# A change to a kernel

A Trainium2 kernel in raw Bass. Each change is traced through the code before it is run; then its result is given, and at the end why.

## The inputs

From the reference program:

~~~python
kernel_name = 'mk_metaformer_d2_conv_nchw128_r2_36a2cf'
~~~

The reference program's inputs, by name, type and shape:

~~~text
x: float32 [4, 64, 128, 128]
L0_conv_s_ll: float32 [64]
L0_conv_s_lh: float32 [64]
L0_conv_s_hl: float32 [64]
L0_conv_s_hh: float32 [64]
L0_conv_w1: float32 [64, 256]
L0_conv_b1: float32 [64]
L0_conv_w2: float32 [256, 64]
L0_conv_b2: float32 [256]
L0_ffn_gate_w: float32 [32, 64]
L0_ffn_gate_b: float32 [32]
L0_ffn_weight1: float32 [32, 65, 256]
L0_ffn_weight2: float32 [32, 257, 64]
L1_conv_w_ud: float32 [64, 64, 9]
L1_conv_w_du: float32 [64, 64, 9]
L1_conv_w_lr: float32 [64, 64, 9]
L1_conv_w_rl: float32 [64, 64, 9]
L1_ffn_router_w: float32 [64, 8]
L1_ffn_router_b: float32 [8]
L1_ffn_expert_w: float32 [8, 64, 64]
L1_ffn_expert_b: float32 [8, 64]
~~~

## The kernel

This version passes the check below. Parts that the changes do not touch are left out, as marked.

~~~python
import numpy as np
import concourse.bass as bass
from concourse import mybir
from contextlib import ExitStack
F32 = mybir.dt.float32
F32R = mybir.dt.float32r
BF16 = mybir.dt.bfloat16
U32 = mybir.dt.uint32
ACT = mybir.ActivationFunctionType
ALU = mybir.AluOpType
AXX = mybir.AxisListType.X
P = 128
B, C, H, W = 4, 64, 128, 128
HP, WP = H // 2, W // 2
JR = 4
N = JR * W
# ... lines 17 to 19 left out
TOK = HP * W
E0, HID, K0 = 32, 256, 8
# ... lines 22 to 24 left out
TAPS = 9
ND = 5
PAD = 8
# ... lines 28 to 33 left out
def wait(engine, sem, count):
    if not isinstance(count, int) or count > 0:
        engine.wait_ge(sem, count)
def settle(engine, sem):
    engine.sem_inc(sem, 1)
def pipelined(engine, step, total, unroll, lag, tail=0, head=1):
# ... lines 40 to 50 left out
class Chain:
    def __init__(self, engine, sem, base=0, count=0):
        self.engine, self.sem, self.base, self.count = engine, sem, base, count
    def __call__(self, instruction):
        self.count += 1
        instruction.then_inc(self.sem, 1)
        self.engine.wait_ge(self.sem, self.base + self.count)
def bcast(ap, axis, count):
    out = ap.unsqueeze(axis)
    shape = list(out.shape)
    shape[axis] = count
    return out.to_broadcast(shape)
class Mem:
# ... lines 64 to 69 left out
    def ps(self, name, shape=(P, 512), dt=F32):
# ... lines 71 to 79 left out
TILES = N // P
TW = P + G2
def load_mixture(sp, g, a):
    def load(dst, src):
        sp.dma_start(dst, src, allow_slow_non_contiguous=True).then_inc(g.mix_loaded, 16)
# ... lines 85 to 90 left out
class Views:
    def __init__(self, tensor, at):
        self.tensor, self.at = tensor, at
    def take(self, *shape, parts=P):
# ... lines 95 to 101 left out
        sizes = {c: s for c, s in zip(names, shape)}
        return v.rearrange(f"p ({' '.join(names)}) -> p {' '.join(names)}", **sizes)
def x_chunk(a, c, t):
    src = a["x"].rearrange("b c (j t) w -> b t c j w", t=2)
    return src[c % B, t][:, c // B * JR:c // B * JR + JR, :]
def setup_block0(nc, g, a):
    with ExitStack() as ctx:
# ... lines 109 to 118 left out
        psT = m.ps("psT")
        psG = m.ps("psG")
        psB = m.ps("psB")
        loaded, ident_ready, const_ready = m.sem("loaded"), m.sem("ident"), m.sem("const")
# ... lines 123 to 129 left out
        with nc.Block() as block:
            @block.sync
            def _(sp):
                def load(dst, src, sem):
                    sp.dma_start(dst, src, allow_slow_non_contiguous=True).then_inc(sem, 16)
# ... lines 135 to 148 left out
            def _(pool):
                pool.memset(g.ident, 0.0).then_inc(ident_ready, 1)
                pool.wait_ge(ident_ready, 1)
                pool.affine_select(out=g.ident, in_=g.ident, compare_op=ALU.not_equal, fill=1.0,
                                   base=0, pattern=[[-1, P]], channel_multiplier=1).then_inc(ident_ready, 1)
            @block.vector
            def _(dve):
# ... lines 156 to 163 left out
                dve.memset(g.E[:, TOK:TOK + PAD], SENTINEL)
                dve.memset(sg[0:C], 1.0)
                dve.memset(sg[C:P], -1.0)
                for q in range(4):
                    part = slice(q * E0, q * E0 + E0)
                    dve.memset(g.hpc[part], float(P * (q % 2)))
                    for p in range(2):
                        dve.memset(g.base[part, p:p + 1], float((2 * p + q // 2) * 2 * TOK + q % 2))
                for i in range(K0):
                    last = dve.memset(g.thr[:, i:i + 1], float(K0 - i))
                link(last)
                dve.wait_ge(ident_ready, 2)
                for q in range(4):
                    dve.tensor_copy(g.swapm[:, q * E0:q * E0 + E0], g.ident[:, (q ^ 1) * E0:(q ^ 1) * E0 + E0])
                for b2 in range(2):
                    dve.tensor_tensor(g.sel64[:, b2 * E0:b2 * E0 + E0],
                                      g.ident[:, 2 * b2 * E0:2 * b2 * E0 + E0],
                                      g.ident[:, (2 * b2 + 1) * E0:(2 * b2 + 2) * E0], ALU.add)
                dve.tensor_copy(g.sele[0:E0], bcast(g.ident[0:E0, 0:E0], 1, 4))
                dve.tensor_tensor(g.Cm[:], g.ident, g.J[:], ALU.subtract).then_inc(const_ready, 1)
                dve.wait_ge(loaded, 16 * NL)
                dve.wait_ge(s_loaded, 16 * NS)
                dve.scalar_tensor_tensor(tmp[:, 0], w2n[:, 1], sg[:], w2n[:, 0], ALU.mult, ALU.add)
                link(dve.scalar_tensor_tensor(tmp[:, 1], w2n[:, 3], sg[:], w2n[:, 2], ALU.mult, ALU.add))
                dve.tensor_tensor(tmp[:, 2], tmp[:, 0], tmp[:, 1], ALU.add)
                link(dve.tensor_tensor(tmp[:, 3], tmp[:, 0], tmp[:, 1], ALU.subtract))
                dve.tensor_scalar(g.b2c[:], tmp[:, 2:4, C], 0.5, None, ALU.mult)
                dve.tensor_scalar(bcomb[:], bcast(tmp[:, 2:4, 0:C], 2, 2), 0.5, None, ALU.mult).then_inc(rec_ready, 1)
# ... lines 192 to 197 left out
                link(dve.tensor_scalar(es[:], es[:], 0.5, None, ALU.mult))
                dve.tensor_tensor(es[:, 1:2], es[:, 1:2], sg[:], ALU.mult)
                link(dve.tensor_tensor(es[:, 3:4], es[:, 3:4], sg[:], ALU.mult))
                T = psT[:, 0:4 * C].rearrange("p (j o) -> p j o", j=4)
                dve.tensor_scalar(tmp[:, 0, 0:C], T[:, 0], es[:, 0:1], None, ALU.mult)
                link(dve.tensor_scalar(tmp[:, 1, 0:C], T[:, 2], es[:, 2:3], None, ALU.mult))
                dve.scalar_tensor_tensor(tmp[:, 2, 0:C], T[:, 1], es[:, 1:2], tmp[:, 0, 0:C], ALU.mult, ALU.add)
                link(dve.scalar_tensor_tensor(tmp[:, 3, 0:C], T[:, 3], es[:, 3:4], tmp[:, 1, 0:C],
                                              ALU.mult, ALU.add))
                dve.tensor_tensor(g.Alow[:, 0], tmp[:, 2, 0:C], tmp[:, 3, 0:C], ALU.add)
                link(dve.tensor_tensor(g.Alow[:, 1], tmp[:, 2, 0:C], tmp[:, 3, 0:C], ALU.subtract))
# ... lines 209 to 213 left out
            def _(act):
# ... lines 215 to 222 left out
                act.activation(es[:], s4[:], ACT.Exp).then_inc(exp_ready, 1)
            @block.tensor
            def _(pe):
                pe.wait_ge(ident_ready, 2)
                pe.wait_ge(loaded, 16 * NL)
                for j in range(4):
                    pe.transpose(psT[:, j * C:j * C + C], w1n[:, j].rearrange("o h c -> o (h c)"), g.ident[0:C, 0:C])
                pe.transpose(psG[:, 0:E0], gwn[:].rearrange("e h c -> e (h c)"), g.ident[0:E0, 0:E0]).then_inc(turned, 1)
                pe.wait_ge(rec_ready, 1)
                for v in range(2):
                    last = pe.transpose(psB[:, v * P:v * P + P], bcomb[:, v].rearrange("p r c -> p (r c)"), g.ident)
# ... lines 234 to 238 left out
def wavelet_mixer(nc, g, a):
    LAG = 5
    PAIRS = CHUNKS // 2
    with ExitStack() as ctx:
        m = Mem(nc, ctx, "wm")
        xc = [m.ps("xc0"), m.ps("xc1")]
        va, rec, tc, tt, lg, tv = (m.ps(n) for n in ("va", "rec", "tc", "tt", "lg", "tv"))
# ... lines 246 to 250 left out
        s.update(zip(("trstd", "glog"), g.scan_sems[1][4:6]))
        exact_ready = m.sem("exact")
        xh, xl = ([m.sb(f"{n}{i}", [P, N], F32R) for i in range(2)] for n in ("xh", "xl"))
        sq_hi, sq_lo, Jr, Cmr = m.sb("sqh", [P, N], F32R), m.sb("sql", [P, N], F32R), g.Jr, m.sb("Cmr", [P, P], F32R)
# ... lines 255 to 261 left out
        with nc.Block() as block:
# ... lines 263 to 302 left out
            def _(pe):
# ... lines 304 to 314 left out
                def low(c):
# ... lines 316 to 319 left out
                    for v in range(2):
                        last = pe.matmul(tv[v * C:v * C + C, 0:N // 2], g.Alow[:, v], nv[:, v], start=True, stop=True)
# ... lines 322 to 339 left out
                def turn(c):
                    wait(pe, s["tcopied"], c)
                    for j in range(JR):
                        last = pe.transpose(tt[:, j * P:j * P + P], buf(c)[:, j * W:j * W + W], g.ident)
                    last.then_inc(s["tturned"], 1)
                def restore(c):
                    wait(pe, s["low_s"], c + 1)
                    wait(pe, s["x1"], c)
                    for v in range(2):
                        last = pe.matmul(rec[:, v * (N // 2):(v + 1) * (N // 2)], g.Brec[:, v], lowS[c % 2],
# ... lines 350 to 367 left out
            def _(act):
# ... lines 369 to 373 left out
                def log_of_variance(c):
                    wait(act, s["var"], c + 1)
                    wait(act, s["normed"], c - 1)
                    act.activation(rr[c % 2], va[:], ACT.Ln, bias=g.eps[:, 0:1]).then_inc(s["lnv"], 1)
                def rstd(c):
                    act.wait_ge(s["lnv"], c + 1)
                    act.activation(rr[c % 2], rr[c % 2], ACT.Exp, scale=-0.5).then_inc(s["rstd"], 1)
                def copy_low(c):
# ... lines 382 to 385 left out
                    act.activation(lowS[c % 2], tv[:, 0:N // 2], ACT.Identity, bias=g.b1[:]).then_inc(s["low_s"], 1)
                def token_rstd(pair):
                    wait(act, s["tvar"], 2 * pair + 2)
                    wait(act, s["glog"], pair)
                    act.activation(trs, tv[:], ACT.Ln, bias=g.eps[:, 1:2]).then_inc(s["tln"], 1)
                    act.wait_ge(s["tln"], pair + 1)
                    act.activation(trs, trs, ACT.Exp, scale=-0.5).then_inc(s["trstd"], 1)
# ... lines 393 to 410 left out
            def _(pool):
                def low_of_square(c):
                    wait(pool, s["high"], c + 1)
                    pool.tensor_tensor(sq_lo[:], sq[c % 2], sq_hi[:].bitcast(F32), ALU.subtract).then_inc(s["parts"], 1)
                def low_of_x(c):
                    wait(pool, s["xhigh"], c + 1)
                    wait(pool, s["centred"], c - 1)
                    pool.tensor_tensor(xl[c % 2][:], buf(c), xh[c % 2][:].bitcast(F32), ALU.subtract
# ... lines 419 to 427 left out
            def _(dve):
# ... lines 429 to 433 left out
                def add_restored(c):
                    wait(dve, s["rec"], c + 1)
                    xv = buf(c).rearrange("p (q v) -> p v q", v=2)
                    for v in range(2):
                        last = dve.scalar_tensor_tensor(xv[:, v], rec[:, v * (N // 2):(v + 1) * (N // 2)],
# ... lines 439 to 444 left out
                def normalise(c):
                    wait(dve, s["rstd"], c + 1)
                    wait(dve, s["low"], c - 1)
                    dve.tensor_tensor(nn[c % 2], xc[c % 2][:], rr[c % 2], ALU.mult).then_inc(s["normed"], 1)
# ... lines 449 to 452 left out
                def scale_logits(pair):
# ... lines 454 to 456 left out
                    at = p * (TOK + PAD) + k * N
                    dve.tensor_tensor(g.E[:, at:at + N], lg[:], trs, ALU.mult).then_inc(s["glog"], 1)
                def block_top(pair):
                    k, p = divmod(pair, B // 2)
                    at = p * (TOK + PAD) + k * N
                    wait(dve, s["glog"], pair + 1)
                    dve.max(out=g.cand[:, p, k * K0:k * K0 + K0], in_=g.E[:, at:at + N])
                for c in range(2):
                    high_of_x(c)
                for c in range(CHUNKS + LAG + 1):
                    if now(c - 3):
                        add_restored(c - 3)
                    if now(c):
                        high_of_square(c)
                    if now(c + 2):
                        high_of_x(c + 2)
                    if now(c - 5) and c % 2 == 0:
                        scale_logits((c - 5) // 2)
                    if c >= 7 and c % 2 == 1:
                        block_top((c - 7) // 2)
                    if now(c - 1):
                        normalise(c - 1)
                    if now(c - 3):
                        copy_tokens(c - 3)
W_NAMES = ("w_ud", "w_du", "w_lr", "w_rl")
def tap_blocks(t, pi):
    Tv = t.rearrange("p (d po c) -> p d po c", d=ND, po=2)
    rows = slice(pi * C, pi * C + C)
    if pi == 0:
        return [(Tv[rows, 0:5, 0, :], 0, 5), (Tv[rows, 1:5, 1, :], 1, 4)]
    return [(Tv[rows, 0:4, 0, :], 1, 4), (Tv[rows, 0:5, 1, :], 0, 5)]
def tap_pieces(t, taps_of):
    for pi in range(2):
        for dst, t0, taps in tap_blocks(t, pi):
            yield dst, taps_of[pi * C:pi * C + C, t0:t0 + 2 * taps - 1:2, :]
def load_taps(sp, g, a, i, wn):
    for h in range(2):
        sp.dma_start(wn[:, h], a[W_NAMES[i]].rearrange("o c t -> o (c t)")).then_inc(g.taps_loaded, 16)
def turn_taps(pe, g, i, wn, unit, out):
    pe.wait_ge(g.taps_loaded, 32 * (i + 1) if i < 2 else 32 * len(W_NAMES))
    wv = wn.rearrange("o h (c t) -> o t (h c)", t=TAPS)
    for t in range(TAPS):
        last = pe.transpose(out[:, t * C:t * C + C], wv[:, t], unit)
    last.then_inc(g.taps_turned, 1)
def copy_taps(dve, g, i, turned, at):
    dst, src = list(tap_pieces(g.T[i][:], turned[:, 0:TAPS * C].rearrange("p (t c) -> p t c", t=TAPS)))[at]
# ... lines 503 to 508 stand in the diff
        v.take(P), v.take(2 * E0), v.take(4, E0), v.take(1), v.take(K0), v.take(2))
    g.small_at = v.at
# ... lines 511 to 517 stand in the diff
        ex = Views(g.X, 0).take(2 * TOK + PAD)
        v = Views(g.X, g.small_at)
        gath, xcg = v.take(2, K0, C), v.take(2, K0, C)
        sqg = gath
        mx, own, oth = v.take(2, 8), v.take(2, 17), v.take(2, 17)
        mg, nb, zt, rz = v.take(2), v.take(2), v.take(2), v.take(2)
        oT = v.take(2, 2, 2, E0)
        v.at -= 4 * K0 * K0
        cmp1, cmp2 = v.take(2, K0, K0), v.take(2, K0, K0)
        cnt, chosen, lst, lst2, wgt = (v.take(2, K0) for _ in range(5))
        jf = v.take(2, K0)
        mean, var, pooled = v.take(2, K0), v.take(2, K0), v.take(2, C)
        rzm = v.take(2, 2)
        hid = g.W1[:, 0:ROUNDS, :]
        hT = g.W1[:, 16:16 + ROUNDS, :].rearrange("p e h -> p (e h)").rearrange(
            "p (t r x) -> p t r x", t=2, r=ROUNDS)
        outS = gath.rearrange("p a k c -> p (a k c)")[:, 0:N]
        idx = m.sb("idx", [P, 2, K0], U32)
        jdx = m.sb("jdx", [P, 2, K0], U32)
        rows = m.sb("rows", [P, 2, K0], U32)
        pT = m.sb("pT", [P, E0, 32])
        warm = m.sb("warm", [P, 1])
        wn, wf = m.sb("wn", [C, 2, C * TAPS]), m.sb("wf", [P, TAPS, C])
        psw, psp, pst, pso = (m.ps(n) for n in ("psw", "psp", "pst", "pso"))
        psh = m.ps("psh", (P, ROUNDS * HID))
        chain, swap_ready, swapped, biased, exped, packed, swapped2, rows_ready, gathered = (
            m.sem(n) for n in ("chain", "swr", "sw", "nb", "exp", "pk", "sw2", "rows", "gath"))
        indexed, vln, vexp, pooled_r, poolT, pT_r, hid_r, hT_r, out_r, oT_r, outT_r, done = (
            m.sem(n) for n in ("mi", "vln", "vexp", "pool", "poolT", "pT", "hid", "hT", "out", "oT", "outT", "dn"))
        hid_s, hid_t, removed, padded_r, shared, mixed, scales_r, out_s = g.setup_sems[2:10]
        taps_copied, taps_lo, cleared = m.sem("tcp"), m.sem("tlo"), m.sem("clr")
        pair_of = [g.E[:, 0:TOK], g.E[:, TOK + PAD:2 * TOK + PAD]]
        rest_of = [g.E[:, 0:TOK + PAD], g.E[:, TOK:2 * TOK + PAD]]
        data_of = [ex[:, 0:TOK], ex[:, TOK + PAD:2 * TOK + PAD]]
        padded = [ex[:, 0:TOK + PAD], ex[:, TOK:2 * TOK + PAD]]
        with nc.Block() as block:
            @block.sync
            def _(sp):
                load_taps(sp, g, a, 0, wn)
                for sem in g.scan_sems[1][4:6] + g.xin[0:B]:
# ... lines 558 to 562 left out
            def _(dve):
# ... lines 564 to 572 left out
                link(dve.tensor_scalar(nb, mg, g.gate_b[:], -1.0, ALU.add, ALU.mult))
                dve.tensor_scalar(nb, nb, g.gate_b[:], None, ALU.add).then_inc(biased, 1)
                for p in range(2):
                    dve.max_index(out=idx[:, p], in_max=mx[:, p], in_values=pair_of[p]).then_inc(indexed, 1)
                    dve.wait_ge(indexed, p + 1)
                    dve.tensor_single_scalar(jdx[:, p], idx[:, p], 7, ALU.logical_shift_right)
                    link(dve.tensor_copy(own[:, p, K0:2 * K0], idx[:, p]))
                    dve.tensor_scalar(rows[:, p], own[:, p, K0:2 * K0], 2.0, base[:, p:p + 1],
                                      ALU.mult, ALU.add).then_inc(rows_ready, 1)
                link(dve.tensor_copy(jf, jdx[:]))
                link(dve.scalar_tensor_tensor(jf, jf, float(P), own[:, :, K0:2 * K0], ALU.mult, ALU.add))
                dve.wait_ge(exped, 4)
                dve.tensor_scalar(own[:, :, K0:2 * K0], jf, hpc, None, ALU.add).then_inc(packed, 1)
                dve.wait_ge(packed, 1)
                dve.wait_ge(swapped2, 1)
                link(dve.tensor_copy(oth, psw[:, 64:98].rearrange("p (a b) -> p a b", a=2)))
                shape = [P, 2, K0, K0]
                mine = [own[:, :, i * K0:i * K0 + K0].unsqueeze(3).to_broadcast(shape) for i in range(2)]
                them = [oth[:, :, i * K0:i * K0 + K0].unsqueeze(2).to_broadcast(shape) for i in range(2)]
                dve.tensor_tensor(cmp1, them[0], mine[0], ALU.is_equal)
                link(dve.tensor_tensor(cmp2, them[1], mine[1], ALU.is_lt))
                link(dve.tensor_tensor(cmp1, cmp1, cmp2, ALU.mult))
                link(dve.tensor_tensor(cmp2, them[0], mine[0], ALU.is_gt))
                link(dve.tensor_tensor(cmp1, cmp1, cmp2, ALU.add))
                link(dve.tensor_reduce(cnt, cmp1, AXX, ALU.add))
                dve.tensor_tensor(zt, own[:, :, 16], oth[:, :, 16], ALU.add)
                link(dve.tensor_tensor(chosen, cnt, bcast(thr, 1, 2), ALU.is_lt))
                dve.reciprocal(rz, zt)
                dve.tensor_tensor(lst, chosen, own[:, :, 0:K0], ALU.mult)
                link(dve.tensor_scalar(lst2, chosen, -SENTINEL, SENTINEL, ALU.mult, ALU.add))
                dve.tensor_tensor(wgt, lst, bcast(rz, 2, K0), ALU.mult)
                link(dve.tensor_tensor(lst2, lst2, lst, ALU.add))
                dve.wait_ge(padded_r, 3)
                dve.match_replace(out=rest_of[0], in_to_replace=lst2[:, 0], in_values=padded[0], imm_value=0.0
                                  ).then_inc(removed, 1)
                dve.wait_ge(gathered, 16 * 2 * K0)
                link(dve.tensor_reduce(mean, gath, AXX, ALU.add))
                link(dve.tensor_scalar(mean, mean, 1.0 / C, None, ALU.mult))
                link(dve.tensor_tensor(xcg, gath, bcast(mean, 3, C), ALU.subtract))
# ... lines 612 to 617 stand in the diff
                dve.tensor_reduce(pooled, xcg.rearrange("p a k c -> p a c k"), AXX, ALU.add
                                  ).then_inc(pooled_r, 1)
# ... lines 620 to 632 stand in the diff
                act.wait_ge(biased, 1)
                for p in range(2):
                    act.activation(own[:, p, 0:K0], mx[:, p], ACT.Exp, bias=nb[:, p:p + 1]).then_inc(exped, 1)
                for p in range(2):
                    act.activation(data_of[p], pair_of[p], ACT.Exp, bias=nb[:, p:p + 1],
                                   accum_out=own[:, p, 16:17]).then_inc(exped, 1)
                act.wait_ge(g.taps_turned, 1)
                act.activation(wf[:], psh[:, 0:TAPS * C].rearrange("p (t c) -> p t c", t=TAPS), ACT.Copy
                               ).then_inc(taps_copied, 1)
                act.wait_ge(cleared, 1)
                act.wait_ge(taps_copied, 1)
                for hi, src in tap_pieces(g.Thi[:], wf):
                    act.activation(hi, src, ACT.Copy).then_inc(g.taps_hi, 1)
                act.wait_ge(vln, 1)
                act.activation(var, var, ACT.Ln, bias=g.eps[:, 1:2]).then_inc(vexp, 1)
                act.wait_ge(vexp, 1)
                act.activation(var, var, ACT.Exp, scale=-0.5).then_inc(vexp, 1)
                act.activation(warm[:], g.eps[:, 0:1], ACT.Gelu)
                act.wait_ge(padded_r, 3)
                act.wait_ge(poolT, 1)
                act.activation(pT[0:C, :, 0:B], psp[0:C, 0:P].rearrange("p (b e) -> p e b", b=B), ACT.Copy
                               ).then_inc(pT_r, 1)
                for r in range(0, ROUNDS, 2):
                    act.wait_ge(hid_r, r + 2)
                    act.activation(hid[:, r:r + 2], psh[:, r * HID:(r + 2) * HID].rearrange("p (r n) -> p r n", r=2),
                                   ACT.Copy).then_inc(hid_s, 1)
                turned = psh[:].rearrange("p (r t x) -> p t r x", r=ROUNDS, t=2)
                act.wait_ge(hid_t, 1)
                for t in range(2):
                    act.activation(hT[:, t], turned[:, t], ACT.Gelu).then_inc(hT_r, 1)
                act.wait_ge(out_r, 1)
                act.activation(outS, pso[:], ACT.Copy).then_inc(out_s, 1)
                src = psh[0:C, 0:ROUNDS * P].rearrange("c (r j x) -> c r j x", r=ROUNDS, j=GROUPS)[:, :, :, 0:B]
                act.wait_ge(outT_r, 1)
                for h in range(2):
                    last = act.activation(
                        oT[0:C, :, :, h].rearrange("c a b (r j) -> c (a b) r j", r=ROUNDS),
                        src.rearrange("c r j b -> c b r j"), ACT.Copy)
                last.then_inc(oT_r, 1)
                act.wait_ge(scales_r, 1)
                act.wait_ge(outT_r, 2)
                for p in range(2):
                    for h in range(2):
                        last = act.activation(g.D[:, p, h * C:h * C + C], pst[:, p * C:p * C + C], ACT.Copy,
                                              scale=rzm[:, h, p:p + 1])
                last.then_inc(mixed, 1)
                act.wait_ge(mixed, 1)
            @block.gpsimd
            def _(pool):
                pool.memset(ex[:, TOK:TOK + PAD], SENTINEL).then_inc(padded_r, 1)
                pool.memset(pT[0:C], 0.0).then_inc(padded_r, 1)
                for t in (g.yh, g.yl, g.Thi):
                    pool.memset(t[:].bitcast(F32), 0.0)
                pool.memset(g.Tlo[:].bitcast(F32), 0.0).then_inc(cleared, 1)
                for p in range(2):
                    pool.wait_ge(rows_ready, p + 1)
                    for i in range(K0):
                        pool.indirect_dma_start(
                            out=gath[:, p, i, :], out_offset=None,
                            in_=g.x1tok.rearrange("b j w (h c) -> (b j w h) c", h=2),
# ... lines 693 to 707 stand in the diff
                pe.wait_ge(swap_ready, 1)
                pe.matmul(psw[:, 0:2], swapm, mg, start=True, stop=True).then_inc(swapped, 1)
                turn_taps(pe, g, 0, wn[:], g.ident[0:C, 0:C], psh)
# ... lines 711 to 716 stand in the diff
                                     start=True, stop=True)
                last.then_inc(poolT, 1)
                pe.wait_ge(pT_r, 1)
                pe.wait_ge(g.experts_loaded, 16 * 3 * 8)
                for r in range(ROUNDS):
                    for j in range(GROUPS):
                        e = GROUPS * r + j
                        last = pe.matmul(psh[32 * j:32 * j + 32, r * HID:(r + 1) * HID], pT[0:C + 1, e],
                                         g.W1[0:C + 1, e, :], start=True, stop=True)
                    last.then_inc(hid_r, 1)
                for r in range(ROUNDS):
                    pe.wait_ge(hid_s, r // 2 + 1)
                    for t in range(2):
# ... lines 730 to 735 stand in the diff
                        for j in range(GROUPS):
# ... lines 737 to 746 stand in the diff
                              g.ident[0:C, 0:C], start=True, stop=False)
# ... lines 748 to 753 stand in the diff
def load_x1(sp, g, n, buf):
    sp.dma_start(buf, g.x1s[n:n + 1].rearrange("t p n -> p (t n)")).then_inc(g.xin[n % B], 16)
def apply_and_first_scan(nc, g, a):
    BEHIND = 11
# ... lines 758 to 763 stand in the diff
        sq_hi, sq_lo = ([m.sb(f"{n}{i}", [P, N], F32R) for i in range(2)] for n in ("sqh", "sql"))
        Jr = g.Jr
        dl = [m.ps(f"dl{i}") for i in range(2)]
        vv = dl[1]
        banks = [m.ps(f"xc{u}", (P, 2 * N)) for u in range(2)]
        xc = [t[:].rearrange("p (h n) -> p h n", h=2)[:, :, 0:N // 2] for t in banks]
        ps = [m.ps(f"ps{r}") for r in range(2)]
        xin, x2_out = g.xin, m.sems("x2o", B)
        s = {n: m.sem(n) for n in ("delta", "x2", "centred", "squared", "var", "lnv", "rstd", "normed")}
        s.update(zip(("hi", "full", "lo", "conv"), g.scan_sems[0][:4]))
        s.update(zip(("high", "parts"), g.setup_sems[0:2]))
        Xv = g.X[:].rearrange("p (s n) -> p s n", s=2)
        Xl = g.X[:].rearrange("p (s b j w) -> p s b j w", s=2, b=B, j=HP)
        early = [early_buffer(g, b) for b in range(B)]
        late = [g.E[:, b * N:b * N + N] for b in range(B)]
        inner = slice(2, 2 + 64)
        spare = Views(g.E, 6 * N)
        wn, unit = spare.take(2, C * TAPS, parts=C), spare.take(C, parts=C)
        FREE = 4 * PAIRS - BEHIND
        sq_early = [Xv[:, 0, (b + 1) * HP * WP - N:(b + 1) * HP * WP] for b in range(2)]
        sq_late = [g.E[:, (B + b) * N:(B + b) * N + N] for b in range(2)]
        def sq(n):
            return (sq_late if n >= SWITCH else sq_early)[n % 2]
        def buf(n):
            return (late if n >= SWITCH else early)[n % B]
        def halves(t):
            return t.rearrange("p (h n) -> p h n", h=2)
        def line(t, i):
            n = 4 * t - BEHIND + i
            return n if 0 <= n < LINES else None
        with nc.Block() as block:
            @block.sync
            def _(sp):
                def load(n):
                    wait(sp, x2_out[n % B], n // B * 16)
                    wait(sp, s["centred"], n - B + 1)
                    load_x1(sp, g, n, buf(n))
                for n in range(CHUNKS):
                    if n + 2 < CHUNKS:
# ... lines 803 to 810 left out
            def _(pe):
                def convolve(n):
                    out = ps[n % 2][:, 0:B * 64].rearrange("p (b w) -> p b w", b=B)
                    pe.wait_ge(s["hi"], n)
                    for t in (g.Tlo, g.Thi):
                        for d in range(ND):
                            pe.matmul(out, t[:, d * P:d * P + P], g.yh[:, :, d:d + 64],
                                      start=(t is g.Tlo and d == 0), stop=False)
                    pe.wait_ge(s["lo"], n)
                    for d in range(ND):
                        last = pe.matmul(out, g.Thi[:, d * P:d * P + P], g.yl[:, :, d:d + 64],
                                         start=False, stop=(d == ND - 1))
                    last.then_inc(s["conv"], 1)
                def delta(n):
                    k, p = divmod(n // 2, 2)
                    at = p * (TOK + PAD) + k * N
                    wait(pe, s["x2"], n)
                    wait(pe, s["lnv"], n - 1)
                    for i in range(2):
                        last = pe.matmul(dl[i][:], g.D[i * C:i * C + C, p], g.E[i * C:i * C + C, at:at + N],
                                         start=True, stop=True)
                    last.then_inc(s["delta"], 2)
                def centre(n):
                    wait(pe, s["x2"], n + 1)
                    wait(pe, s["normed"], n - 1)
                    src = buf(n).rearrange("p (q v) -> p v q", v=2)
                    for h, v in ((0, 0), (1, 1), (0, 1), (1, 0)):
                        rows = slice(h * C, h * C + C)
                        last = pe.matmul(xc[n % 2][v * C:v * C + C, h], g.Cm[rows, rows], src[rows, v],
                                         start=True, stop=True)
                    last.then_inc(s["centred"], 1)
                def variance(n):
                    wait(pe, s["parts"], n + 1)
                    wait(pe, s["high"], n + 1)
                    wait(pe, s["lnv"], n)
                    wait(pe, s["x2"], min(n // 2 * 2 + (4 if n % 2 else 2), CHUNKS))
                    pe.matmul(vv[:], Jr[:], sq_hi[n % 2][:], start=True, stop=False)
                    pe.matmul(vv[:], Jr[:], sq_lo[n % 2][:], start=False, stop=True).then_inc(s["var"], 1)
                for t in range(STEPS):
                    for i in range(4):
                        n = line(t, i)
                        if n is not None and n >= 1:
# ... lines 853 to 860 stand in the diff
                            variance(2 * t)
                            centre(2 * t + 1)
                        if n == FREE:
                            pe.wait_ge(s["normed"], CHUNKS - 1)
                            pe.wait_ge(g.unit_ready, 1)
                            turn_taps(pe, g, 1, wn, unit, banks[0])
            @block.scalar
            def _(act):
                load_ln_exp(nc, act)
                def square(n):
                    wait(act, s["centred"], n + 1)
                    wait(act, s["normed"], n - 1)
                    act.activation(halves(sq(n)), xc[n % 2], ACT.Square).then_inc(s["squared"], 1)
                    wait(act, s["var"], n - 1)
                    act.activation(halves(sq_hi[n % 2][:]), xc[n % 2], ACT.Square).then_inc(s["high"], 1)
                def rstd(n):
                    wait(act, s["var"], n + 1)
                    act.activation(sq(n), vv[:], ACT.Ln, bias=g.eps[:, 0:1]).then_inc(s["lnv"], 1)
                    act.wait_ge(s["lnv"], n + 1)
                    act.activation(sq(n), sq(n), ACT.Exp, scale=-0.5).then_inc(s["rstd"], 1)
                for t in range(PAIRS + 1):
                    if t < PAIRS:
                        square(2 * t)
                    if t >= 1:
                        rstd(2 * t - 1)
                    if t < PAIRS:
                        rstd(2 * t)
                        square(2 * t + 1)
            @block.gpsimd
            def _(pool):
                pool.memset(g.T[1][:], 0.0).then_inc(g.blank[1], 1)
                for n in range(CHUNKS):
                    pool.wait_ge(s["high"], n + 1)
                    pool.wait_ge(s["squared"], n + 1)
                    wait(pool, s["var"], n - 1)
                    pool.tensor_tensor(sq_lo[n % 2][:], sq(n), sq_hi[n % 2][:].bitcast(F32), ALU.subtract
                                       ).then_inc(s["parts"], 1)
            @block.vector
            def _(dve):
                def split(x, n):
                    wait(dve, s["full"], n)
                    dve.wait_ge(s["hi"], n + 1)
                    dve.tensor_tensor(g.yl[:, :, inner], x, g.yh[:, :, inner].bitcast(F32), ALU.subtract
                                      ).then_inc(s["lo"], 1)
                def scan_line(n):
                    x = Xl[:, n % 2, :, n // 2:n // 2 + 1, :].rearrange("p b j w -> p b (j w)")
                    if n == 0:
                        wait(dve, s["normed"], B)
                        dve.tensor_copy(g.yh[:, :, inner], x).then_inc(s["hi"], 1)
                        split(x, 0)
                        return
                    conv = ps[n % 2][:, 0:B * 64].rearrange("p (b w) -> p b w", b=B)
# ... lines 913 to 915 left out
                    dve.scalar_tensor_tensor(g.yh[:, :, inner], conv, 0.0, x, ALU.max, ALU.add
                                             ).then_inc(s["hi"], 1)
# ... lines 918 to 923 left out
                def norm(n):
# ... lines 925 to 927 left out
                    dve.tensor_tensor(Xv[:, :, at:at + JR * WP], xc[n % 2], halves(sq(n)), ALU.mult
# ... lines 929 to 945 left out
def scan_pass(nc, g, a, i):
# ... lines 947 to 949 left out
    with ExitStack() as ctx:
        m = Mem(nc, ctx, f"s{i}")
        ps = [m.ps(f"ps{c}") for c in range(2)]
# ... lines 953 to 959 left out
        taps = {q: m.ps(f"tp{q}", (P, 2 * N)) for q in NEXT}
        unit = m.sb("unit", [C, C])
        folded = m.ps("fold") if i == 3 else None
# ... lines 963 to 971 left out
        with nc.Block() as block:
# ... lines 973 to 987 left out
            def _(pe):
                def convolve(n, u):
                    for c in range(2):
                        out = ps[c][:, 0:2 * 64].rearrange("p (b w) -> p b w", b=2)
# ... lines 992 to 1015 left out
            def _(dve):
                def step(n):
                    j, slot = place(n)
                    x = line(j, slot) if vertical else xs[n % RING][:]
                    for c in range(2):
                        conv = ps[c][:, 0:2 * 64].rearrange("p (b w) -> p b w", b=2)
# ... lines 1022 to 1058 left out
            if turn:
                @block.scalar
                def _(act):
                    def pair_of_rows(k, odd):
                        for c in range(2):
                            act.wait_ge(y_ready[c], 2 * k + 2)
                        for h in range(2):
                            for v in range(2):
                                dst = Xv[h * C:h * C + C, v, :, bass.ds(63 - k, 1), :]
                                src = g.ring[2 * odd + 1 - h][v * C:v * C + C, :, inner]
                                last = act.activation(dst.rearrange("p b j w -> p b (j w)"), src, ACT.Copy)
# ... lines 1070 to 1090 left out
def mixture_constants(m, g):
    g.rx, g.unit, g.rev = m.sb("rx", [P, TW]), m.sb("unit", [P, P]), m.sb("rev", [P, E1])
    g.bb, g.bhi, g.bias = m.sb("bb", [ROWS, 2, C]), m.sb("bhi", [ROWS, 2 * C], F32R), m.sb("bias", [ROWS, 2 * C], F32R)
    g.r16, g.hmask = m.sb("r16", [ROWS, G2]), m.sb("hmask", [ROWS, 2])
    g.sel, g.zero = m.sb("sel", [ROWS, G2, C], F32R), m.sb("zero", [P, 1])
    g.x2 = [[m.sb(f"x2_{u}{i}", [P, N]) for i in range(2)] for u in range(2)]
    g.x2_in = [[m.sem(f"x2i{u}{i}") for i in range(2)] for u in range(2)]
    g.mix_blank, g.mix_folded, g.mix_chain = (m.sem(n) for n in ("mix_blank", "mix_folded", "mix_chain"))
def blank_mixture(pool, g):
# ... lines 1100 to 1103 left out
    pool.memset(g.bias[:].bitcast(F32), 0.0).then_inc(g.mix_blank, 1)
# ... lines 1105 to 1108 left out
def prepare_mixture(dve, g, n, folded):
# ... lines 1110 to 1129 left out
    elif n == BLOCKS + 3:
        dve.wait_ge(g.mix_chain, BLOCKS + 1)
        dve.tensor_tensor(g.bb[:], bcast(g.bn[:], 1, 2), bcast(g.hmask[:], 2, C), ALU.mult).then_inc(g.mix_chain, 1)
# ... lines 1133 to 1135 left out
    elif n == BLOCKS + 5:
        dve.wait_ge(g.mix_chain, BLOCKS + 3)
        dve.tensor_copy(g.bias[2 * G2:4 * G2], g.bhi[2 * G2:4 * G2].bitcast(F32))
    elif n == BLOCKS + 6:
        dve.tensor_tensor(g.bias[4 * G2:ROWS], flat[4 * G2:ROWS], g.bhi[4 * G2:ROWS].bitcast(F32), ALU.subtract)
# ... lines 1141 to 1148 left out
def top2_mixture(nc, g, a, y_out):
# ... lines 1150 to 1156 left out
    with ExitStack() as ctx:
        m = Mem(nc, ctx, "tm")
        rx, unit, rev, zero, sel, bias, wexp, rbias = g.rx, g.unit, g.rev, g.zero, g.sel, g.bias, g.wexp, g.rbias
        x2, x2_in = g.x2, g.x2_in
        yo = [m.sb(f"yo{i}", [P, N]) for i in range(2)]
        nd = [[m.sb(f"nd{u}{i}", [P, 2, N]) for i in range(2)] for u in range(2)]
        Z = [m.sb(f"Z{i}", [P, 2, N]) for i in range(4)]
        V, LV = (m.sb(n, [P, GR]) for n in ("V", "LV"))
        R = [m.sb(f"R{u}", [P, GR]) for u in range(2)]
# ... lines 1166 to 1169 left out
        gT = [m.sb(f"gT{i}", [ROWS, N], F32R) for i in range(2)]
        bankA, bankB = m.ps("bankA"), m.ps("bankB")
        po = [m.ps(f"po{i}") for i in range(2)]
        pg = [m.ps(f"pg{i}", (P, 2 * N)) for i in range(2)]
# ... lines 1174 to 1195 left out
        with nc.Block() as block:
# ... lines 1197 to 1232 left out
            def _(pe):
                def tiles(t, i):
                    n = 2 * t + i
                    wait(pe, s["x3"], n + 1)
                    for bank, t0, done, free in order:
# ... lines 1238 to 1243 left out
                        last.then_inc(s[done], 1)
# ... lines 1245 to 1253 left out
                def broadcast(t, q):
# ... lines 1255 to 1258 left out
                    for h in range(2):
                        at = h * E1 + 2 * ep
                        last = pe.matmul(pg[q % 2][:, h * N:h * N + N], sel[:, at:at + 2].rearrange("p e c -> p (e c)"),
                                         gT[i][:], start=True, stop=True)
                    last.then_inc(s["bcast"], 1)
                def biases(t, i):
                    wait(pe, s["y"], 2 * t + i - 1)
                    pe.matmul(po[i][:], bias[:], gT[i][:], start=True, stop=False, skip_group_check=True)
# ... lines 1267 to 1293 left out
            def _(act):
                load_ln_exp(nc, act)
                def read_tiles(t, i):
# ... lines 1297 to 1300 left out
                    for bank, t0, done, free in order:
                        wait(act, s[done], n + 1)
                        rows = (i * TILES + t0) * 2
                        tv = bank[:, 0:2 * TW].rearrange("p (t x) -> p t x", t=2)
                        for v in range(2):
                            for h in range(2):
                                r = rows + 2 * v + h
                                act.activation(tv[:, v, h * C:h * C + C], tv[:, v, h * C:h * C + C], ACT.Square,
                                               accum_out=V[:, r:r + 1]).then_inc(act_chain, 1)
# ... lines 1310 to 1314 left out
                def rstd(t):
                    act.activation(LV[:], V[:], ACT.Ln, bias=g.eps[:, 1:2], scale=1.0 / C).then_inc(s["lnv"], 1)
                    wait(act, s["gates"], t - 1)
                    act.wait_ge(s["lnv"], t + 1)
                    act.activation(R[t % 2][:], LV[:], ACT.Exp, scale=-0.5).then_inc(s["rstd"], 1)
# ... lines 1320 to 1324 left out
                for t in range(STEPS):
# ... lines 1326 to 1330 left out
                    if now(t - 1):
                        wait(act, s["shifted"], t)
                        act.activation(EX[:], L[:], ACT.Exp).then_inc(s["exp"], 1)
# ... lines 1334 to 1339 left out
            def _(pool):
# ... lines 1341 to 1344 left out
                def scale(t):
                    wait(pool, s["rstd"], t + 1)
                    wait(pool, s["logits"], 4 * t + 4)
                    pool.tensor_tensor(L[:], L0[:], over(R[t % 2][:]), ALU.mult).then_inc(s["logits_used"], 1)
# ... lines 1349 to 1351 left out
                def weigh(t):
# ... lines 1353 to 1356 left out
                    pool.tensor_tensor(F1[:], F1[:], EX[:], ALU.mult).then_inc(s["weighed"], 1)
                def split(t):
                    u = t % 2
                    link = Chain(pool, pool_chain, base=t * POOL_LINKS, count=1)
# ... lines 1361 to 1366 left out
                    link(pool.tensor_tensor(plain, F1[:], over(total[:]), ALU.mult))
                    link(pool.tensor_tensor(scaled, plain, over(R[u][:]), ALU.mult))
                    link(pool.tensor_tensor(gp[u][:, :, 0:2, 0], both, none, ALU.add))
                    link(pool.tensor_tensor(gp[u][:, :, 0:2, 1], both, gp[u][:, :, 0:2, 0].bitcast(F32), ALU.subtract))
# ... lines 1371 to 1384 left out
            def _(dve):
                def z_of(t, q):
# ... lines 1387 to 1391 left out
                    dve.tensor_tensor(Z[q % 4][:], pg[q % 2][:].rearrange("p (h n) -> p h n", h=2), nd[t % 2][i][:],
                                      ALU.mult).then_inc(s["z"], 1)
# ... lines 1394 to 1400 left out
                def choose(t, n):
                    revb = rev[:].unsqueeze(1).to_broadcast(wide)
                    def linked(instruction, count):
                        instruction.then_inc(chain, 1)
                    def before(count):
                        dve.wait_ge(chain, t * LINKS + count)
# ... lines 1407 to 1409 left out
                    elif n == 1:
                        before(1)
                        dve.tensor_tensor(L[:], L[:], over(m1[:]), ALU.subtract).then_inc(s["shifted"], 1)
                    elif n == 2:
                        dve.wait_ge(s["shifted"], t + 1)
                        linked(dve.scalar_tensor_tensor(A_[:], L[:], 0.0, revb, ALU.is_equal, ALU.mult), 2)
# ... lines 1416 to 1422 left out
                    elif n == 5:
                        wait(dve, s["exp"], t + 1)
                        before(4)
                        linked(dve.scalar_tensor_tensor(L[:], F1[:], NEVER, L[:], ALU.mult, ALU.add), 5)
# ... lines 1427 to 1432 left out
                    elif n == 8:
                        before(7)
                        linked(dve.tensor_tensor(A_[:], A_[:], revb, ALU.mult), 8)
# ... lines 1436 to 1465 left out
def metaformer_kernel(nc, a, out):
    g = Shared()
    with ExitStack() as ctx:
        m = Mem(nc, ctx, "g")
        g.x1s = nc.dram_tensor("x1s", [CHUNKS, P, N], F32).ap()
        g.x1tok = nc.dram_tensor("x1tok", [B, HP, W, P], F32).ap()
        g.x2s = nc.dram_tensor("x2s", [CHUNKS, P, N], F32).ap()
# ... lines 1473 to 1479 left out
        g.taps_loaded, g.unit_ready, g.taps_turned, g.taps_hi, g.taps_cleared = (
            m.sem(f"w_{n}") for n in ("ld", "id", "tn", "hi", "clr"))
        g.blank = {1: m.sem("w_b1"), 2: m.sem("w_b2")}
        g.blank[3] = g.blank[2]
        g.scan_sems = [[m.sem(f"{n}{r}") for n in ("hi", "full", "lo", "conv", "turned", "staged")] for r in range(2)]
        g.X = m.sb("X", [P, 2 * SLOT])
        v = Views(g.X, 0)
        g.xr = [v.take(N) for _ in range(XBUFS)]
        g.sq, g.rr, g.nn, g.tsq = ([v.take(N) for _ in range(2)] for _ in range(4))
        g.lowS = [v.take(N // 2) for _ in range(2)]
        g.ts = [v.take(N) for _ in range(4)]
        g.trs = v.take(N)
        v = Views(g.X, 2 * (TOK + PAD))
        g.W1, g.W2 = v.take(E0, HID), v.take(E0, 2, C)
        g.ident, g.Alow, g.Brec, g.Gc = v.take(P), v.take(2, C), v.take(2, P), v.take(2 * E0)
        g.w2bias = v.take(C, parts=E0)
        g.small_at = v.at
        with ExitStack() as early:
            me = Mem(nc, early, "g")
            g.E = me.sb("E", [P, 2 * TOK + PAD])
            g.T = {}
            with ExitStack() as choice:
                mc = Mem(nc, choice, "g")
                g.cand = mc.right("cand", [P, B // 2, NG * K0])
# ... lines 1504 to 1507 left out
                g.Thi, g.Tlo = me.sb("Thi", [P, ND * P], F32R), me.sb("Tlo", [P, ND * P], F32R)
# ... lines 1509 to 1546 left out
~~~

## The check

Each version is built for the chip and then run in the instruction-level simulator with its race detector on. The run must end, and the outputs must be finite and agree with the reference within bounds. A version can fail by a data race, a semaphore race, a deadlock, NaN or inf, wrong values, a read of memory that it has not written, or a refusal by the build. The simulator fills memory that was never written with NaN and refuses most reads of bytes that still belong to an earlier tile.

## Change 1, to the kernel above

~~~diff
--- before.py
+++ after.py
@@ -503,6 +503,9 @@
     dve.wait_ge(g.blank[i], 1)
     dve.wait_ge(g.taps_turned, i + 1)
     dve.tensor_copy(dst, src)
+def hold_clock(pe, g, out, count):
+    for _ in range(count):
+        pe.matmul(out[:, 0:P], g.ident, g.ident, start=True, stop=True)
 def choice_constants(g):
     v = Views(g.X, g.small_at)
     g.swapm, g.sel64, g.sele, g.hpc, g.thr, g.base = (
@@ -511,7 +514,6 @@
 def expert_choice(nc, g, a):
     GROUPS = 4
     ROUNDS = E0 // GROUPS
-    SHARE = 5 * N
     with ExitStack() as ctx:
         m = Mem(nc, ctx, "ec")
         swapm, sel64, sele, hpc, thr, base = g.swapm, g.sel64, g.sele, g.hpc, g.thr, g.base
@@ -612,6 +614,8 @@
                 link(dve.tensor_tensor(sqg, xcg, xcg, ALU.mult))
                 link(dve.tensor_reduce(var, sqg, AXX, ALU.add))
                 dve.tensor_scalar(var, var, 1.0 / C, None, ALU.mult).then_inc(vln, 1)
+                link(dve.tensor_scalar(rzm[:, 1], rz, hpc, 1.0 / P, ALU.mult, ALU.mult))
+                dve.tensor_tensor(rzm[:, 0], rz, rzm[:, 1], ALU.subtract).then_inc(scales_r, 1)
                 dve.wait_ge(vexp, 2)
                 link(dve.tensor_tensor(wgt, wgt, var, ALU.mult))
                 link(dve.tensor_tensor(xcg, xcg, bcast(wgt, 3, C), ALU.mult))
@@ -620,13 +624,9 @@
                 dve.wait_ge(removed, 1)
                 dve.match_replace(out=rest_of[1], in_to_replace=lst2[:, 1], in_values=padded[1], imm_value=0.0
                                   ).then_inc(removed, 1)
-                link(dve.tensor_scalar(rzm[:, 1], rz, hpc, 1.0 / P, ALU.mult, ALU.mult))
-                dve.tensor_tensor(rzm[:, 0], rz, rzm[:, 1], ALU.subtract).then_inc(scales_r, 1)
                 dve.wait_ge(removed, 2)
-                dve.tensor_tensor(pair_of[0][:, SHARE:TOK], data_of[0][:, SHARE:TOK], pair_of[0][:, SHARE:TOK],
-                                  ALU.subtract).then_inc(done, 1)
                 dve.tensor_tensor(pair_of[1], data_of[1], pair_of[1], ALU.subtract).then_inc(done, 1)
-                dve.wait_ge(done, 2)
+                dve.wait_ge(done, 1)
             @block.scalar
             def _(act):
                 load_ln_exp(nc, act)
@@ -693,15 +693,13 @@
                             in_offset=bass.IndirectOffsetOnAxis(ap=rows[:, p, i:i + 1], axis=0),
                         ).then_inc(gathered, 16)
                 pool.wait_ge(cleared, 1)
-                pool.wait_ge(gathered, 16 * 2 * K0)
-                pool.wait_ge(pooled_r, 1)
                 pool.wait_ge(g.taps_hi, 4)
                 for (hi, src), (lo, _) in zip(tap_pieces(g.Thi[:], wf), tap_pieces(g.Tlo[:], wf)):
                     pool.tensor_tensor(lo, src, hi.bitcast(F32), ALU.subtract).then_inc(taps_lo, 1)
                 pool.wait_ge(taps_lo, 4)
                 pool.wait_ge(removed, 1)
-                pool.tensor_tensor(pair_of[0][:, 0:SHARE], data_of[0][:, 0:SHARE], pair_of[0][:, 0:SHARE],
-                                   ALU.subtract).then_inc(shared, 1)
+                pool.wait_ge(pooled_r, 1)
+                pool.tensor_tensor(pair_of[0], data_of[0], pair_of[0], ALU.subtract).then_inc(shared, 1)
                 pool.wait_ge(shared, 1)
             @block.tensor
             def _(pe):
@@ -711,6 +709,8 @@
                 pe.wait_ge(packed, 1)
                 pe.matmul(psw[:, 64:98], swapm, own.rearrange("p a b -> p (a b)"), start=True, stop=True
                           ).then_inc(swapped2, 1)
+                pe.wait_ge(gathered, 16 * 2 * K0)
+                hold_clock(pe, g, pso, 20)
                 pe.wait_ge(pooled_r, 1)
                 for p in range(2):
                     last = pe.matmul(psp[0:C, p * 2 * E0:(p + 1) * 2 * E0], pooled[:, p], sel64,
@@ -730,6 +730,7 @@
                         at = r * HID + t * P
                         last = pe.transpose(psh[:, at:at + P], hid[:, r, t * P:t * P + P], g.ident)
                 last.then_inc(hid_t, 1)
+                hold_clock(pe, g, pso, 5)
                 for r in range(ROUNDS):
                     for t in range(2):
                         pe.wait_ge(hT_r, t + 1)
@@ -737,10 +738,12 @@
                             last = pe.matmul(pso[32 * j:32 * j + 32, r * C:r * C + C], hT[:, t, r, 32 * j:32 * j + 32],
                                              g.W2[:, GROUPS * r + j, t, :], start=(t == 0), stop=(t == 1))
                 last.then_inc(out_r, 1)
+                hold_clock(pe, g, pst, 3)
                 pe.wait_ge(out_s, 1)
                 for r in range(ROUNDS):
                     last = pe.transpose(psh[0:C, r * P:r * P + P], outS[:, r * C:r * C + C], g.ident)
                 last.then_inc(outT_r, 1)
+                hold_clock(pe, g, pst, 2)
                 pe.wait_ge(oT_r, 1)
                 for p in range(2):
                     pe.matmul(pst[:, p * C:p * C + C], oT[0:C, p].rearrange("p b h e -> p (b h e)"),
@@ -748,6 +751,7 @@
                     last = pe.matmul(pst[:, p * C:p * C + C], sele[0:E0].rearrange("p q e -> p (q e)"), g.w2bias,
                                      start=False, stop=True)
                 last.then_inc(outT_r, 1)
+                hold_clock(pe, g, pso, 8)
 def early_buffer(g, b):
     at = SLOT + (b + 1) * HP * WP
     return g.X[:, at - N:at]
@@ -758,6 +762,7 @@
     LINES = 128
     PAIRS = CHUNKS // 2
     STEPS = (LINES + BEHIND + 3) // 4
+    FILL = 3
     SWITCH = CHUNKS // 2
     with ExitStack() as ctx:
         m = Mem(nc, ctx, "af")
@@ -853,8 +858,12 @@
                             convolve(n)
                         if i == 0 and t < PAIRS:
                             delta(2 * t)
+                            if t < FILL:
+                                hold_clock(pe, g, ps[0], 3)
                         if i == 1 and t < PAIRS:
                             centre(2 * t)
+                            if t < FILL:
+                                hold_clock(pe, g, ps[0], 6)
                         if i == 2 and 1 <= t <= PAIRS:
                             variance(2 * t - 1)
                         if i == 3 and t < PAIRS:
~~~

### Trace

1. The hunks in order.
 - `hold_clock(pe, g, out, count)` is new: PE matmuls `g.ident` × `g.ident` into `out[:, 0:P]`, start and stop both true, no semaphore.
 - `SHARE` is removed.
 - DVE: the two `rzm` instructions and `scales_r` move up, before `wait_ge(vexp, 2)`.
 - DVE tail: the `pair_of[0]` part is removed; `done` goes from 2 to 1.
 - Pool: the waits on `gathered` and `pooled_r` leave the front of the taps; `pooled_r` returns after `removed`; Pool subtracts the whole of `pair_of[0]`.
 - PE in `expert_choice`: a wait on `gathered`, and holds of 20, 5, 3, 2, 8 into `pso`, `pso`, `pst`, `pst`, `pso`.
 - `apply_and_first_scan`: `FILL = 3`, holds of 3 and 6 into `ps[0]` for t = 0, 1, 2.

2. Operand legality. `g.ident` is `v.take(P)`, fp32, [128, 128], already an operand of `pe.transpose`. Output is 128 fp32 columns, 512 bytes, inside one 2 KiB bank. fp32 matmuls from SBUF into PSUM are already there (`swapm`, `mg`). All 128×128 of `ident` is written at setup by the memset and `affine_select`.

3. Moved `rzm`. Does it read `rz` and `hpc` after they are written? `dve.reciprocal(rz, zt)` comes many links earlier, and `wgt` already consumes `rz` before this point. `rzm` is its own `v.take(2, 2)`, taken after `v.at -= 4 * K0 * K0` and the two 128-element `cmp` tiles that re-cover `oT` (256 elements), so it does not lie under `oT`. The first instruction is linked (`Chain` increments and waits), and the second reads it and increments `scales_r` once. ACT waits `scales_r, 1` before `scale=rzm[...]`. `Chain` counts for itself, so an earlier link shifts nothing.

4. DVE tail. `done` now has one increment, from the `pair_of[1]` subtract, and `dve.wait_ge(done, 1)` matches it. No printed line elsewhere waits on `done`.

5. Pool's whole subtract. Pair 0 is E[0:8192]. The first `match_replace` writes `rest_of[0]` = E[0:8200]; the second writes E[8192:16392]. Pool waits `removed, 1`, which only the first can supply, since DVE itself does `wait_ge(removed, 1)` before the second. Could the second overlap Pool? It starts at 8192, Pool ends at 8192: disjoint, on the `ex` side as well. `data_of[0]` was written by ACT under `exped`, and DVE waited `exped, 4` before `removed`. DVE's subtract touches only `pair_of[1]`. Disjoint accesses, with each producer ordered.

6. Pool's moved waits. The taps loop reads `wf` and `g.Thi`, writes `g.Tlo`. `taps_hi, 4` comes from ACT after `taps_copied, 1`, and `cleared` covers the memsets. Does it need `gathered`? The gathers land in `gath`, inside `g.X`; the taps touch `wf`, `Thi`, `Tlo`, which are separate allocations. The later `pooled_r, 1` still implies that all gathers landed, because DVE waits `gathered, 16 * 2 * K0` before pooling. Deadlock: `taps_hi` needs `biased`, `exped`, `taps_turned`, none of which needs Pool's later steps.

7. PE's wait on `gathered` 256: 2 × 8 gathers × 16 = 256, the full total, so partial counts cannot satisfy it. The gathers need `rows_ready`, issued by DVE before `packed`; `swapped2`, which DVE needs next, is issued by PE before this wait. No cycle.

8. Holds against readers in `expert_choice`.
 - 20 and 5 into `pso`: ACT's only read of `pso` waits `out_r`, which comes later on PE. The first real matmul per quadrant and r has start=True, so leftover data is overwritten.
 - 3 into `pst` after `out_r`: ACT is reading `pso` then, a different bank. `pst` is read only after `outT_r, 2`.
 - 2 into `pst` after the first `outT_r`: ACT reads `psh`. The real `pst` group opens afterwards with start=True.
 - 8 into `pso` at the end: ACT reads `pst`; its `pso` read finished, as PE waited `out_s, 1`.
 No hold interrupts an open accumulation group.

9. The last 8 have no completion wait of their own. May they run into the next phase? Assuming banks are given in declaration order, `pso` is bank 3, later the second half of `xc0`, written by PE's `centre` and read by ACT only after `centred`. The Trainium skill's TensorE page states that matmuls complete in program order, so that increment covers the holds.

10. The riskiest read: `g.ident` inside `apply_and_first_scan`, where `g.X` is recycled. Offsets: TOK = 8192, so W1 starts at 2 × 8200 = 16400, W2 at 24592, `ident` at 28688..28816. With SLOT = 4 × 64 × 64 = 16384 (implied by the `Xl` rearrange), early buffers occupy 19968..20480, 24064..24576, 28160..28672, 32256..32768. The third ends 16 elements short of `ident`. `sq_early` lies in slot 0 at 3584..4096 and 7680..8192. None touches it.

11. `norm(n)` writes both slots. The line giving `at` is left out; chunk layout (b = n % 4, four rows per n // 4) gives n = 3, slot 1: 16384 + 12288 = 28672..28928, right over `ident`. Does a hold still read it? The last holds follow `delta(4)` and `centre(4)` at t = 2, i = 0 and 1. `norm(3)` multiplies by `sq(3)`, produced by ACT's `rstd(3)`, which waits `var` ≥ 4; that is `variance(3)`, PE at t = 2, i = 2, after both holds. Norms 0..2 land at 16384, 20480, 24576 (256 each), clear of `ident`. With FILL = 4 the read would collide; 3 is the last safe value.

12. `ps[0]` at t < 3: `line(2, 3)` = 0 and convolve needs n ≥ 1, so the first `convolve(1)` is at t = 3 into `ps[1]`, and `convolve(2)` opens `ps[0]` with start=True. DVE reads `ps[0]` for a line only after its convolution. No reader meets a hold.

13. Weighing: no fault follows from the printed lines. The riskiest access is the t = 2 read of `g.ident` before `norm(3)`, closed by `wait(act, s["var"], n + 1)` with `variance(2 * t - 1)` behind the holds on PE. The forecast is that the version should pass, with residual doubt in the left-out `norm` address lines.

Verdict before the run: it passes the check (chance of passing: 88 in 100).

### Result

The version failed with a data race.

~~~text
RaceCondition: Serialization hazard (Pool instruction with Q7 core 4 reading SBUF partitions 64-79 then Pool instruction with Q7 core 0 reading SBUF partitions 64-79): the earlier instruction completes at semaphore $187 >= 256 and engine Pool has only waited for $187 >= 0 when the current instruction issues; two Q7 cores both reading, or both writing, the same 16 SBUF partitions at the same time can corrupt data and hang the Pool engine (seen on trn2 hardware). Make the Pool engine wait for the earlier instruction's completion before it issues the current one.
Earlier instruction:
I-5343 :  PL DMACopy out=[dt.float32@g_X_set+30619:[[32768, 128], [1, 64]]] in=[dt.float32@x1tok_set:[[64, 65536], [1, 64]], dt.uint32@ec_rows_set+15:[[16, 128], [1, 1]], R[Pool_last_index_5341]] queue=qPoolDynamic mode=Copy oob_is_err=True cce_op=AluOpType.bypass single_packet=False ant_dge_precooked=False  update:S[ec_gath]+=16
Current instruction:
I-5348 :  PL TensorTensor out=[dt.float32r@g_Tlo_set+40960:[[640, 64], [128, 4], [1, 64]]] in=[dt.float32@ec_wf_set+36928:[[576, 64], [128, 4], [1, 64]], dt.float32@g_Thi_set+40960:[[640, 64], [128, 4], [1, 64]]] op=AluOpType.subtract  update:S[ec_tlo]++1
~~~

## Trying a fix

The message pairs two Pool instructions. I-5343 is a gather from `pool.indirect_dma_start`: its offsets come from `rows`, column 15, the last of 2 × 8, and its Q7 core 4 reads partitions 64-79. I-5348 is a taps subtract starting at partition 64, so its cores count from there and core 0 reads 64-79. The gather completes at `gathered` >= 256; Pool has waited for 0. Change 1 removed `pool.wait_ge(gathered, 16 * 2 * K0)` before the taps loop; `cleared` and `taps_hi` say nothing about gathers, and `pooled_r` now comes after the loop. Disjoint allocations do not help, since the hazard is two cores on the same partitions. A repair needs all 256 counted before the first such subtract. The wait before the loop covers both `pi` == 1 pieces and everything later; `pooled_r` can stay moved.

~~~diff
--- before.py
+++ after.py
@@ -694,4 +694,5 @@
                         ).then_inc(gathered, 16)
                 pool.wait_ge(cleared, 1)
+                pool.wait_ge(gathered, 16 * 2 * K0)
                 pool.wait_ge(g.taps_hi, 4)
                 for (hi, src), (lo, _) in zip(tap_pieces(g.Thi[:], wf), tap_pieces(g.Tlo[:], wf)):
~~~

Sixteen gathers of 16 give exactly 256, so every gather has completed before a taps subtract issues. No cycle arises: the gathers need only `rows_ready` from DVE, and nothing they need waits for the taps. The wait adds no increment. The remaining risk is a second fault hidden behind this one, chiefly in the `hold_clock` matmuls that read `g.ident` while `g.X` is recycled, or at the end of a block; steps 8 to 12 give good grounds against it. Chance of passing: 90 in 100.

The patched version passed the check.

The run confirms that the restored `gathered` wait removes the race, and the check found no second fault behind it; the patched version was not run on a chip. The patch cures the fault, but undoes one line of the change and gives up the overlap of taps and gathers, also for the two `pi` == 0 pieces. "A repair needs all 256 counted" is too strong: completed taps subtracts ahead of the gathers would also do.

## Why change 1 failed

The deciding rule comes from the message: two Q7 cores may not both read, or both write, the same 16 SBUF partitions at the same time, whatever the addresses. The Trainium skill's GPSIMD page adds that consecutive Pool instructions are no barrier between cores. Before the change, the wait on `gathered`, with `pooled_r` behind it, protected the loop. A chip is exposed too: the message reports corruption and a possible Pool hang on trn2 hardware.

The trace in hindsight. Step 6 went wrong. It asked "Does it need `gathered`?" and closed on `gath` against `wf`, `Thi`, `Tlo` being "separate allocations". Disjoint bytes were assumed to be enough; which Q7 core serves which partitions was never checked.

The printed code showed it. `rows = slice(pi * C, pi * C + C)` in `tap_blocks` starts pi = 1 at partition 64, while the gathers just before take 128 partitions of the tile `rows[:, p, i:i + 1]`. The hunk deleted the `gathered` wait and moved the `pooled_r` wait behind the taps; either one ahead of them would have ordered the gathers first.

The step's remark that `pooled_r, 1` implies the gathers landed is true, but it helps only what follows that wait. Step 13's "no fault follows from the printed lines" falls with step 6. Step 10's offsets hold: continuing them puts `gath` at 29659, and 29659 + 15 × 64 = 30619, as printed in the message. The `hold_clock` calls stay in the patched version.

To carry over. When a change removes a Pool wait between two Pool instructions, here indirect DMAs and compute, compare the start partitions as well as the addresses. An operand that starts at partition 64 has those partitions served by other Q7 cores than an operand that starts at partition 0. Where two cores would both read, or both write, the same 16 partitions, the later instruction needs a wait or an explicit drain that implies the earlier one's completion.
